# A change to a kernel

A Trainium2 kernel in raw Bass. Each change is traced through the code before it is run; then its result is given, and at the end why.

## The inputs

From the reference program:

~~~python
kernel_name = 'mk_lm_tower_d1_tok_ids1024_r4_6ead93'
~~~

The reference program's inputs, by name, type and shape:

~~~text
x: int32 [4, 1024]
L0_tok_emb_table: float32 [2000, 256]
L0_tok_Wq: float32 [4, 256, 64]
L0_tok_bq: float32 [4, 64]
L0_tok_Wk: float32 [4, 256, 64]
L0_tok_bk: float32 [4, 64]
L0_tok_Wv: float32 [4, 256, 64]
L0_tok_bv: float32 [4, 64]
L0_tok_Wf: float32 [256, 256]
L0_tok_bf: float32 [256]
L0_attn_Wq: float32 [256, 1024]
L0_attn_Wkv: float32 [256, 2048]
L0_attn_Wout: float32 [1024, 256]
L0_attn_b_out: float32 [256]
L0_attn_pos_emb: float32 [64, 64]
L0_ffn_router_w: float32 [8, 256]
L0_ffn_w1: float32 [8, 256, 1024]
L0_ffn_w2: float32 [8, 1024, 256]
~~~

## The kernel

This version passes the check below. Parts that the changes do not touch are left out, as marked.

~~~python
from contextlib import ExitStack
import concourse.bass as bass
from concourse import mybir
F32 = mybir.dt.float32
I32 = mybir.dt.int32
U32 = mybir.dt.uint32
ALU = mybir.AluOpType
ACT = mybir.ActivationFunctionType
AX = mybir.AxisListType.X
ds = bass.ds
P = 128
B, S, D = 4, 1024, 256
R = B * S
T = S // P
NT = R // P
KC = D // P
HB = 512
H1, DH = 4, 64
H2 = 16
NPAIR = B * H2 // 2
# ... lines 21 to 26 left out
    def __init__(self, eng, sem, base=0):
        self.eng, self.sem, self.base, self.n = eng, sem, base, 0
# ... lines 29 to 38 left out
        last = nc.vector.bn_stats(stats[:, i, :], x[:, i, :])
# ... lines 40 to 42 left out
        last = nc.vector.bn_aggr(mv[:, i, :], stats[:, i, :])
# ... lines 44 to 46 left out
        last = nc.vector.tensor_scalar(out[:, i, :], x[:, i, :], mv[:, i, 0:1], rstd[:, i:i + 1],
                                       ALU.subtract, ALU.mult)
    inc_last(last)
def token_stage(nc, keep, ids, emb, pos, wq, bq, wk, bk, wv, bv, wf, bf, b_out):
    with ExitStack() as ctx:
        def sb(name, shape, dt=F32):
            return ctx.enter_context(nc.sbuf_tensor(name, shape, dt))
        def sem(name):
            return ctx.enter_context(nc.semaphore(name))
        rows, hT = keep.rows, keep.hT
        ids_sb = sb("ids_sb", [P, NT], I32)
        pos_sb = sb("pos_sb", [P, T, D])
        wq_sb, wk_sb, wv_sb, wf_sb = (sb(n, [P, KC, D]) for n in ("wq1", "wk1", "wv1", "wf1"))
        bq_sb, bk_sb = sb("bq1", [P, 2]), sb("bk1", [P, 2])
        bv_sb, bf_sb = sb("bv1", [P, D]), sb("bf1", [P, D])
# ... lines 62 to 88 stand in the diff
        n_act = sum(j[3] == "act" for j in jobs)
        n_dve = len(jobs) - n_act
        nb = len(work)
        def done_before(j, who):
            return sum(k[3] == who for k in jobs[:j])
        def first(name):
            return next(j for j, k in enumerate(jobs) if k[0] == name)
        block = ctx.enter_context(nc.Block())
        @block.sync
        def _(sp):
            sp.dma_start(ids_sb[:, :], ids).then_inc(s_ids, 16)
            sp.dma_start(pos_sb[:, :, :], pos.rearrange("(t p) d -> p t d", p=P)).then_inc(s_w, 16)
            for dst, src in ((wq_sb, wq), (wk_sb, wk), (wv_sb, wv)):
                for h in range(H1):
                    sp.dma_start(dst[:, :, h * DH:(h + 1) * DH],
                                 src[h].rearrange("(c p) d -> p c d", p=P)).then_inc(s_w, 16)
            sp.dma_start(wf_sb[:, :, :], wf.rearrange("(c p) n -> p c n", p=P)).then_inc(s_w, 16)
            for dst, src in ((bq_sb, bq), (bk_sb, bk)):
                for g in range(2):
                    sp.dma_start(dst[:, g:g + 1], src[2 * g:2 * g + 2, :].rearrange("h (d o) -> (h d) o", o=1)).then_inc(s_w, 16)
            sp.dma_start(bv_sb[:, :], bv.rearrange("h d -> (h d)").partition_broadcast(P)).then_inc(s_w, 16)
            sp.dma_start(bf_sb[:, :], bf.partition_broadcast(P)).then_inc(s_w, 16)
            sp.dma_start(bout[:, :], b_out.partition_broadcast(P)).then_inc(s_w, 16)
        n_w = 16 * (1 + 3 * H1 + 1 + 4 + 3)
        @block.gpsimd
        def _(pool):
            pool.wait_ge(s_ids, 16)
            for t in range(NT):
                pool.indirect_dma_start(rows[:, t, :], None, emb,
                                        bass.IndirectOffsetOnAxis(ap=ids_sb[:, t:t + 1], axis=0)).then_inc(s_gather, 16)
# ... lines 119 to 124 stand in the diff
                dve_links = Count(dve, s_c, b * N_LINKS1)
                nc.vector.tensor_tensor(x[:, :, :], rows[:, ds(b * T, T), :], pos_sb[:, :, :], ALU.add).then_inc(s_x, 1)
                for t in range(T // 2):
                    dve.wait_ge(s_vp, b * n_dve + t + 1)
                    nc.vector.tensor_tensor(
                        v[:, 2 * t:2 * t + 2, :],
                        work[(first("v") + t) % nb][:, :].rearrange("p (a d) -> p a d", a=2),
                        bv_sb[:, :].rearrange("p (o d) -> p o d", o=1).to_broadcast([P, 2, D]),
                        ALU.add).then_inc(s_v, 1)
                dve.wait_ge(s_v, b * n_dve + T // 2)
                def head_max(h):
                    for t in range(T):
                        k = h * T + t
                        dve.wait_ge(s_score, b * H1 * T + k + 1)
                        nc.vector.reduce_max(mx[:, t:t + 1], score[k % 2][:, :], AX).then_inc(s_mx, 1)
                        dve.wait_ge(s_mx, b * H1 * T + k + 1)
                        nc.vector.tensor_scalar(nmx[:, h % 2, t:t + 1], mx[:, t:t + 1], -0.25, None, ALU.mult).then_inc(s_max, 1)
                def head_values(h):
                    dve.wait_ge(s_exp, b * H1 * T + (h + 1) * T)
                    dve_links.link(nc.vector.reciprocal(rsum[:, :], ssum[:, h % 2, :]))
# ... lines 145 to 161 stand in the diff
                        dve.wait_ge(s_root, b * 3 + i + 1)
                    layernorm_rows(nc, dve_links.link, done, src, dst, T, stats, mv, rstd, root, lambda: nc.vector.tensor_copy(rstd[:, 0:1], stats[:, T - 1, 0:1]))
                norm(0, z, z, lambda last: last.then_inc(s_zz, 1))
                dve.wait_ge(s_zz, b * 3 + 1)
# ... lines 166 to 176 stand in the diff
                                        bout[:, :].rearrange("p (o d) -> p o d", o=1).to_broadcast([P, T, D]), ALU.add)
                norm(2, z, z, lambda last: last.then_inc(s_zz, 1))
                dve.wait_ge(s_xT, (b + 1) * n_act)
                assert dve_links.n == N_LINKS1, dve_links.n
        @block.scalar
        def _(act):
            act.wait_ge(s_w, n_w)
            with act.Fori(0, B) as b:
                def empty(j, dst, func=ACT.Copy, **kw):
                    act.wait_ge(s_tr, b * n_act + done_before(j, "act") + 1)
                    nc.scalar.activation(dst, work[j % nb][:, :], func, **kw).then_inc(s_xT, 1)
                for j, (name, g, h, who) in enumerate(jobs[:first("zT")]):
                    half = slice(h * HB, (h + 1) * HB)
                    if name == "xT":
                        empty(j, xT[:, g, half])
# ... lines 192 to 207 stand in the diff
                root(0)
                for j, (name, g, h, who) in enumerate(jobs):
                    half = slice(h * HB, (h + 1) * HB)
                    if name == "zT":
                        empty(j, xT[:, g, half], ACT.Relu)
                root(1)
                root(2)
                for j, (name, g, h, who) in enumerate(jobs):
# ... lines 216 to 218 left out
        def _(pe):
            pe.wait_ge(s_w, n_w)
            with pe.Fori(0, B) as b:
                def bank(j):
                    k = j - nb
                    if k >= 0:
                        who = jobs[k][3]
                        pe.wait_ge(s_xT if who == "act" else s_v,
                                   b * (n_act if who == "act" else n_dve) + done_before(k, who) + 1)
                    return work[j % nb]
                def full(j, last):
                    last.then_inc(s_tr if jobs[j][3] == "act" else s_vp, 1)
                def transposes(j, src, c, h):
                    w = bank(j)
                    for i in range(4):
                        last = nc.tensor.transpose(w[:, i * P:(i + 1) * P],
# ... lines 235 to 242 stand in the diff
                        pe.wait_ge(s_xT, b * n_act + 2 * KC)
                        w = bank(j)
                        for c in range(KC):
                            last = nc.tensor.matmul(w[:, :], (wq_sb if name == "q" else wk_sb)[:, c, g * P:(g + 1) * P],
                                                    xT[:, c, h * HB:(h + 1) * HB], start=(c == 0), stop=(c == KC - 1))
                        full(j, last)
                    else:
                        w = bank(j)
                        for a in range(2):
                            for c in range(KC):
                                t = 2 * g + a
                                last = nc.tensor.matmul(w[:, a * D:(a + 1) * D], xT[:, c, t * P:(t + 1) * P],
# ... lines 255 to 283 stand in the diff
                        transposes(j, z, g, h)
                    elif name == "ff":
                        if g == 0:
                            pe.wait_ge(s_xT, b * n_act + 2 * KC + 8 + 2 * KC)
                        w = bank(j)
                        for a in range(2):
                            for c in range(KC):
                                t = 2 * g + a
                                last = nc.tensor.matmul(w[:, a * D:(a + 1) * D], xT[:, c, t * P:(t + 1) * P],
# ... lines 293 to 299 left out
PER, RISE = 5, 2
BLOCKS = (TMAX // RISE)
TAIL = BLOCKS * PER
# ... lines 303 to 321 left out
SLOTS = 4
# ... lines 323 to 331 left out
def cope_stage(nc, keep, a, saved):
    with ExitStack() as ctx:
        def sb(name, shape, dt=F32):
            return ctx.enter_context(nc.sbuf_tensor(name, shape, dt))
        def sem(name):
            return ctx.enter_context(nc.semaphore(name))
        rows, hT, ident = keep.rows, keep.hT, keep.ident
        w_in = sb("w_in", [P, 3, KC, P])
        wout = [sb(f"wout{s}", [P, D]) for s in range(SLOTS)]
# ... lines 341 to 362 left out
        bmax, tmax = sb("bmax", [P, T, 2]), sb("tmax", [P, T])
        shift = [sb(f"shift{i}", [P, T]) for i in range(2)]
        bm = sb("bm", [P, T])
        nmax = [sb(f"nmax{i}", [P, T]) for i in range(2)]
# ... lines 367 to 372 stand in the diff
        s_zero = sem("shift_row_zeroed")
        s_p, s_over, s_seen, s_relu = sem("p_ready"), sem("over_ready"), sem("p_checked"), sem("relu_ready")
        s_part, s_padd, s_dadd = sem("hinge_for_pool"), sem("hinge_added_by_pool"), sem("hinge_added_by_dve")
        s_gate = sem("gate_used")
# ... lines 377 to 379 left out
        def tail_jobs(s):
            return [("tail", s, i, "act") for i in range(3)] + [("ent", s, 0, "act")]
# ... lines 382 to 384 left out
        def body_jobs(m):
            first = [0, 2, 5, 8, 11, 14, 16, 16, 16]
            return range(first[m], first[m + 1])
        def slot_plan(s):
            nxt, nnxt = (s + 1) % SLOTS, (s + 2) % SLOTS
            plan = [[("row", s, h, "act") for h in range(2)] + [("tt", s, i, "act") for i in range(2)]
                    + [("body", nxt, i, "dve") for i in body_jobs(0)]]
            for m in range(1, GROUPS):
                g = [("sT", s, 2 * m + h, "act") for h in range(2)]
                if m == 1:
                    g += [("tt", s, i, "act") for i in (2, 3)]
                else:
                    g += [("PV", s, m - 2)]
                g += [("body", nxt, i, "dve") for i in body_jobs(m)]
# ... lines 399 to 405 stand in the diff
        pro_plan = [[j for js in pair_jobs(0) for j in js] + tail_jobs(0)]
        pro_plan += [[("body", 0, i, "dve") for i in body_jobs(m)] for m in range(GROUPS)]
        pro_plan[5][0:0] = tail_jobs(1)
        body_plan = [slot_plan(s) for s in range(SLOTS)]
        def is_job(x):
            return x[0] != "PV"
        pro = [j for g in pro_plan for j in g]
        turn = [j for p in body_plan for g in p for j in g if is_job(j)]
# ... lines 414 to 417 left out
        info = {}
# ... lines 419 to 430 left out
        n_turn = place("turn", turn, 0)
        assert [j[3] for j in pro[-NBANK:]] == [j[3] for j in turn[-NBANK:]]
        class Place:
            def __init__(self, eng, part, it):
                self.eng, self.part, self.it = eng, part, it
            def at(self, who, n, part=None):
                part = part or self.part
                if part == "pro":
                    return n
                return n_pro[who] + self.it * n_turn[who] + n
            def job(self, j):
                return info[(self.part, j)]
            def head(self, sem, s, per, n):
                n += s * per + (T if sem is s_pvm else 1 if sem in (s_copied, s_zero) else 0)
                assert n > 0
                self.eng.wait_ge(sem, n if self.part == "pro" else self.it * (SLOTS * per) + n)
        def pe_take(w, j):
# ... lines 448 to 451 left out
            who, n = prev[3], info[before][1]
            if part == w.part:
                w.eng.wait_ge(s_ra if who == "act" else s_rd, w.at(who, n))
            else:
                total = (n_pro if part == "pro" else n_turn)[who]
                w.eng.wait_ge(s_ra if who == "act" else s_rd, w.at(who, n - total))
            return bank[b]
        def pe_need(w, part, j):
            who, n = j[3], info[(part, j)][1]
            w.eng.wait_ge(s_ra if who == "act" else s_rd, w.at(who, n, part))
        def pe_job(w, j, b_of):
            kind, s, i, who = j
# ... lines 464 to 489 left out
            elif kind == "tt":
                part, half = divmod(i, 2)
# ... lines 492 to 504 left out
            last.then_inc(s_fa if who == "act" else s_fd, 1)
            return last
        block = ctx.enter_context(nc.Block())
        def pair_place(it, s):
            if s == 0:
                n = it * 2 + 1
            else:
                n = ((it + 1) % (NPAIR // 2)) * 2
            return n // (H2 // 2), n % (H2 // 2)
        @block.tensor
        def _(pe):
            pe.wait_ge(s_const, 16 * 3)
            pe.wait_ge(s_set, N_SET2)
            w = Place(pe, "pro", 0)
# ... lines 519 to 525 stand in the diff
            with pe.Fori(0, NPAIR // 2) as it:
                w = Place(pe, "turn", it)
                for s in range(SLOTS):
                    for gi, g in enumerate(body_plan[s]):
                        for j in g:
                            if j[0] == "PV":
                                m = j[2]
                                pe_need(w, "turn", ("sT", s, 2 * m + 1, "act") if m > 1 else ("tt", s, 2 * m + 1, "act"))
                                if m == 0:
                                    w.head(s_copied, s, 1, 0)
                                for h in range(2):
                                    last = nc.tensor.matmul(pv[:, h * HB:(h + 1) * HB], v1[s][:, m, :], ex[m % RING][:, h * HB:(h + 1) * HB],
# ... lines 538 to 540 left out
                            if j[0] == "row" and j[2] == 0:
                                w.head(s_m, s, 1, 1)
                            if j[0] == "tt" and j[2] == 0:
                                w.head(s_xt, s, 1, 1)
# ... lines 545 to 555 stand in the diff
                            pe_job(w, j, b_of)
        def act_read(w, j):
            b, n, _ = w.job(j)
            w.eng.wait_ge(s_fa, w.at("act", n))
            return bank[b]
        def act_job(w, j):
            kind, s, i, _ = j
            ps = act_read(w, j)
            half = slice(i % 2 * HB, (i % 2 + 1) * HB)
# ... lines 565 to 574 left out
            elif kind == "tail":
                t0, t1 = 3 * i, min(3 * i + 3, T)
                src = ps[:, 0:(t1 - t0) * TAIL].rearrange("p (t c) -> p t c", t=t1 - t0)
# ... lines 578 to 591 left out
            last.then_inc(s_ra, 1)
# ... lines 593 to 611 left out
        def act_hinges(w, s, m):
            for n in groups_of_hinges(m):
# ... lines 614 to 618 left out
                nc.scalar.activation(relu[n % N_RELU][:, 0:T * cols].rearrange("p (t c) -> p t c", t=T),
                                     above[:, :, a0 * PER:a1 * PER], ACT.Relu, bias=keep.minus[:, l:l + 1]).then_inc(s_relu, 1)
# ... lines 621 to 635 left out
        def _(act):
# ... lines 637 to 650 left out
            with act.Fori(0, NPAIR // 2) as it:
                w = Place(act, "turn", it)
                for s in range(SLOTS):
                    for gi, g in enumerate(body_plan[s]):
                        for j in g:
# ... lines 656 to 659 left out
                            if j[0] == "sT" and j[2] % 2 == 0:
                                m = j[2] // 2
                                w.head(s_pvm, s, T, m + 1 - RING)
                            if j[0] == "tail" and j[2] == 0:
                                w.head(s_gate, s, 1, 2)
                                w.head(s_seen, s, 3, 6)
# ... lines 666 to 672 stand in the diff
                                nc.scalar.activation(nsum[:, :], pv[:, :], ACT.Copy).then_inc(s_copied, 1)
                        act_hinges(w, s + 1, gi)
                        if gi == CHECK_AT:
                            act_check(w, s + 1)
                    tail_exp(w, s + 1)
        def low_of(tab, a0, a1, l):
            first = RISE * a0 + l
            return tab[:, :, first:RISE * (a1 - 1) + l + 1:RISE].rearrange("p t (a o) -> p t a o", o=1)\
# ... lines 681 to 683 left out
        def dve_first(w, s, part, link):
            e = s % 2
            if part == 0:
                w.eng.wait_ge(s_ra, after_ent(w, s))
                link(nc.vector.tensor_tensor(slope[:, :, 0:TMAX - 1], ent[e][:, :, 1:TMAX], ent[e][:, :, 0:TMAX - 1], ALU.subtract))
                if w.part == "turn":
                    w.head(s_seen, s, 3, 0)
                    w.head(s_over, s, 1, 0)
                link(nc.vector.tensor_tensor_scan(above[:, :, :].rearrange("p t c -> p (t c)"),
                                                  carry[:, :, :].rearrange("p t c -> p (t c)"),
                                                  gate[:, :, :].rearrange("p t c -> p (t c)"), 0.0, ALU.mult, ALU.add))
                nc.vector.scalar_tensor_tensor(above[:, :, :], above[:, :, :], 0.5,
                                               table[:, 0:1, :].to_broadcast([P, T, TAIL]), ALU.mult, ALU.add).then_inc(s_p, 1)
                link(nc.vector.tensor_tensor(bend[:, :, 1:TMAX], slope[:, :, 1:TMAX], slope[:, :, 0:TMAX - 1], ALU.subtract))
                w.head(s_p, s, 1, 1)
            else:
                link(nc.vector.tensor_tensor(blocks(gate, 0, BLOCKS), blocks(above, 0, BLOCKS), low_of(slope, 0, BLOCKS, 0), ALU.mult))
                nc.vector.tensor_tensor(f[e][:, :, :], f[e][:, :, :], gate[:, :, :], ALU.add).then_inc(s_gate, 1)
                w.head(s_gate, s, 1, 1)
                link(nc.vector.tensor_tensor(blocks(f[e], 0, BLOCKS), blocks(f[e], 0, BLOCKS), low_of(ent[e], 0, BLOCKS, 0), ALU.add))
# ... lines 704 to 711 left out
        def dve_hinges(w, s, m, link):
            for n in groups_of_hinges(m):
# ... lines 714 to 721 left out
                else:
                    link(nc.vector.tensor_tensor(by_block, by_block, low_of(bend, a0, a1, l), ALU.mult))
                    nc.vector.tensor_tensor(f[s % 2][:, :, a0 * PER:a1 * PER], f[s % 2][:, :, a0 * PER:a1 * PER],
                                            line.rearrange("p (t c) -> p t c", t=T), ALU.add).then_inc(s_dadd, 1)
                    w.head(s_dadd, s, N_DVE, OWN.index(n) + 1)
        def dve_full(w, j):
            b, n, _ = w.job(j)
            w.eng.wait_ge(s_fd, w.at("dve", n))
            return bank[b]
        def dve_job(w, j, rows_at=None):
# ... lines 732 to 738 left out
            elif kind == "out":
                for n in range(2):
                    row = rows[:, ds(rows_at[n], 1), :].rearrange("p o d -> p (o d)")
                    last = nc.vector.scalar_tensor_tensor(row, ps[:, n * D:(n + 1) * D], rcol[:, 2 * i + n:2 * i + n + 1], row,
                                                          ALU.mult, ALU.add)
            last.then_inc(s_rd, 1)
        def dve_last(w, s, link):
# ... lines 746 to 751 left out
            w.eng.wait_ge(s_rd, w.at("dve", w.job(("body", s % SLOTS, 2 * T - 1, "dve"))[1]))
# ... lines 753 to 760 left out
        def _(dve):
            for s in range(SLOTS):
                nc.vector.memset(q[s][DH:P, :], 0.0).then_inc(s_set, 1)
                nc.vector.memset(k[s][DH:P, :], 0.0).then_inc(s_ones, 1)
                nc.vector.memset(v1[s][:, :, DH:P], 1.0).then_inc(s_set, 1)
                nc.vector.memset(wout[s][DH:P, :], 0.0).then_inc(s_set, 1)
# ... lines 767 to 772 left out
            dve.wait_ge(s_ones, SLOTS + 2)
            for s in range(SLOTS):
                nc.vector.memset(k[s][DH:DH + 1, :], 1.0).then_inc(s_set, 1)
            nc.vector.memset(pick[DH:DH + 1, :], 1.0).then_inc(s_set, 1)
# ... lines 777 to 780 left out
            chain = Count(dve, s_c)
            for gi, g in enumerate(pro_plan):
                if gi:
# ... lines 784 to 786 left out
                    if gi <= 2:
                        dve_first(w, 0, gi - 1, chain.link)
                    dve_hinges(w, 0, gi - 1, chain.link)
            dve_last(w, 0, chain.link)
            assert chain.n == per_head, (chain.n, per_head)
            with dve.Fori(0, NPAIR // 2) as it:
                w = Place(dve, "turn", it)
# ... lines 794 to 804 stand in the diff
                    if s == 0:
                        dve.wait_ge(s_saved, 16)
                    for j in body_plan[s][-1]:
                        if j[0] == "sum":
                            dve_job(w, j)
                            w.eng.wait_ge(s_rd, w.at("dve", w.job(j)[1]))
                        elif j[0] == "out":
                            dve_job(w, j, [dve.snap(((it * 2 + s // 2) // (H2 // 2)) * T + 2 * j[2] + n) for n in range(2)])
# ... lines 813 to 815 left out
        def _(pool):
            def pool_hinges(w, s):
# ... lines 818 to 822 left out
                for i, n in enumerate(POOL):
# ... lines 824 to 828 left out
                    nc.gpsimd.tensor_tensor(pieces[:, :, cols], pieces[:, :, cols],
                                            relu[n % N_RELU][:, 0:T * (a1 - a0) * PER].rearrange("p (t c) -> p t c", t=T),
                                            ALU.add).then_inc(s_padd, 1)
# ... lines 832 to 837 left out
            with pool.Fori(0, NPAIR // 2) as it:
                w = Place(pool, "turn", it)
                for s in range(SLOTS):
                    pool_hinges(w, s + 1)
                    pool.wait_ge(s_ra, w.at("act", info[("turn", ("sT", s, 2 * T - 1, "act"))][1]))
                    z = zero[DH:DH + 1, 0:1].to_broadcast([1, S])
                    nc.gpsimd.tensor_tensor(q[s][DH:DH + 1, :], z, z, ALU.add).then_inc(s_zero, 1)
                    w.head(s_zero, s, 1, 1)
        def weights_used(s):
            if s == 2:
                return info[("turn", ("pv", 2, 1, "act"))][1]
            return info[("pro", ("pv", 0, 1, "act"))][1] - n_pro["act"]
        @block.sync
        def _(sp):
            sp.dma_start(saved.rearrange("(t p) d -> p t d", p=P), rows[:, :, :]).then_inc(s_saved, 16)
            sp.dma_start(pos[0:DH, :], a["L0_attn_pos_emb"]).then_inc(s_const, 16)
            sp.dma_start(table[:, :, :].rearrange("p a c -> p (a c)"), a["tables"].rearrange("a c -> (a c)").partition_broadcast(P)).then_inc(s_const, 16)
# ... lines 855 to 877 stand in the diff
        line = ctx.enter_context(nc.psum_tensor("line", [1, P], F32))
        low = ctx.enter_context(nc.sbuf_tensor("lowest", [1, 2], F32))
        s_line, s_low, s_is, s_flag = (ctx.enter_context(nc.semaphore(x)) for x in
                                       ("breach_in_line", "lowest_found", "breach_judged", "flag_set"))
        block = ctx.enter_context(nc.Block())
        @block.tensor
        def _(pe):
            nc.tensor.matmul(line[:, :], keep.excess[:, :], keep.ident[:, :], start=True, stop=True).then_inc(s_line, 1)
# ... lines 886 to 894 left out
def general_cope_stage(nc, keep, a, saved):
    with ExitStack() as ctx:
        def sb(name, shape, dt=F32):
            return ctx.enter_context(nc.sbuf_tensor(name, shape, dt))
        def sem(name):
            return ctx.enter_context(nc.semaphore(name))
        rows, hT, ident = keep.rows, keep.hT, keep.ident
        w_in, wout = sb("gw_in", [P, 3, KC, P]), sb("gwout", [P, D])
# ... lines 903 to 908 left out
        top, ntop, total, recip = (sb(n, [P, 1]) for n in ("gtop", "gntop", "gtotal", "grecip"))
        o, oT = sb("go", [P, P]), sb("goT", [P, P])
        bank = [ctx.enter_context(nc.psum_tensor(f"gbank{i}", [P, HB], F32)) for i in range(8)]
        s_const, s_w, s_set = sem("g_consts_in"), sem("g_weights_in"), sem("g_set")
# ... lines 913 to 919 left out
        CHAIN = 5 + 3 * (TMAX - 1) + 3
        @block.sync
        def _(sp):
            flag = sp.value_load(keep.flag[0:1, 0:1], min_val=0, max_val=1)
            with sp.If(flag == 1):
# ... lines 925 to 927 left out
                wq_r = a["L0_attn_Wq"].rearrange("(c p) n -> p c n", p=P)
                wkv_r = a["L0_attn_Wkv"].rearrange("(c p) n -> p c n", p=P)
                with sp.Fori(0, B) as b:
                    with sp.Fori(0, PB) as hp:
                        col = sp.snap(hp * P)
                        colv = sp.snap(hp * P + H2 * DH)
                        sp.wait_ge(s_add, (b * PB + hp) * T)
                        sp.dma_start(w_in[:, 0, :, :], wq_r[:, :, ds(col, P)]).then_inc(s_w, 16)
                        sp.dma_start(w_in[:, 1, :, :], wkv_r[:, :, ds(col, P)]).then_inc(s_w, 16)
                        sp.dma_start(w_in[:, 2, :, :], wkv_r[:, :, ds(colv, P)]).then_inc(s_w, 16)
                        sp.dma_start(wout[:, :], a["L0_attn_Wout"][ds(col, P), :]).then_inc(s_w, 16)
# ... lines 939 to 941 left out
        def _(pe):
            flag = pe.value_load(keep.flag[0:1, 0:1], min_val=0, max_val=1)
            with pe.If(flag == 1):
                pe.wait_ge(s_const, 48)
                with pe.Fori(0, B) as b:
                    with pe.Fori(0, PB) as hp:
                        pe.wait_ge(s_w, (b * PB + hp) * 64 + 64)
# ... lines 949 to 958 left out
                        with pe.Fori(0, T) as i:
                            pe.wait_ge(s_vc, (b * PB + hp) + 1)
                            for e in range(2):
# ... lines 962 to 965 left out
                                nc.tensor.matmul(bank[2][:, 0:TMAX], qt[:, :], pos[:, :], start=True, stop=True).then_inc(s_sc, 1)
# ... lines 967 to 978 left out
                            nc.tensor.transpose(bank[6][:, 0:P], o[:, :], ident[:, :]).then_inc(s_at, 1)
                            pe.wait_ge(s_ac, m + 1)
                            nc.tensor.matmul(bank[7][:, 0:D], oT[:, :], wout[:, :], start=True, stop=True).then_inc(s_y, 1)
# ... lines 982 to 985 left out
        def _(act):
            flag = act.value_load(keep.flag[0:1, 0:1], min_val=0, max_val=1)
            with act.If(flag == 1):
                with act.Fori(0, B) as b:
                    with act.Fori(0, PB) as hp:
                        act.wait_ge(s_pj, (b * PB + hp) + 1)
                        for h in range(2):
                            half = slice(h * HB, (h + 1) * HB)
# ... lines 994 to 1003 left out
                        with act.Fori(0, T) as i:
                            for e in range(2):
                                n = ((b * PB + hp) * T + i) * 2 + e
                                act.wait_ge(s_oc, n)
                                nc.scalar.activation(qt[:, :], q[e][:, ds(i * P, P)], ACT.Copy).then_inc(s_qt, 1)
                                act.wait_ge(s_sc, n + 1)
                                for h in range(2):
                                    half = slice(h * HB, (h + 1) * HB)
                                    nc.scalar.activation(gate[:, half], bank[h][:, :], ACT.Tanh, scale=0.5)
                                    nc.scalar.activation(f[:, half], bank[h][:, :], ACT.Copy)
                                nc.scalar.activation(ent[:, :], bank[2][:, 0:TMAX], ACT.Copy).then_inc(s_cp, 1)
                                act.wait_ge(s_f, n + 1)
                                nc.scalar.activation(prob[:, :], f[:, :], ACT.Exp, bias=ntop[:, :], accum_out=total[:, :]).then_inc(s_ex, 1)
# ... lines 1017 to 1021 left out
                                nc.scalar.activation(o[:, e * DH:(e + 1) * DH], bank[5][:, 0:DH], ACT.Copy).then_inc(s_oc, 1)
                            m = (b * PB + hp) * T + i
                            act.wait_ge(s_at, m + 1)
                            nc.scalar.activation(oT[:, :], bank[6][:, 0:P], ACT.Copy).then_inc(s_ac, 1)
# ... lines 1026 to 1028 left out
        def _(dve):
            flag = dve.value_load(keep.flag[0:1, 0:1], min_val=0, max_val=1)
            with dve.If(flag == 1):
# ... lines 1032 to 1034 left out
                with dve.Fori(0, B) as b:
                    with dve.Fori(0, PB) as hp:
                        with dve.Fori(0, T) as i:
                            for e in range(2):
                                n = ((b * PB + hp) * T + i) * 2 + e
                                dve.wait_ge(s_cp, n + 1)
                                chain = Count(dve, s_c, n * CHAIN)
# ... lines 1042 to 1062 left out
                            at = dve.snap(b * T + i)
                            dve.wait_ge(s_y, m + 1)
                            nc.vector.tensor_tensor(rows[:, ds(at, 1), :].rearrange("p o d -> p (o d)"),
                                                    rows[:, ds(at, 1), :].rearrange("p o d -> p (o d)"), bank[7][:, 0:D], ALU.add).then_inc(s_add, 1)
            with dve.Else():
                dve.nop()
def route_stage(nc, keep, a, xp):
    with ExitStack() as ctx:
        def sb(name, shape, dt=F32):
            return ctx.enter_context(nc.sbuf_tensor(name, shape, dt))
        def sem(name):
            return ctx.enter_context(nc.semaphore(name))
# ... lines 1075 to 1087 left out
        before, total = sb("before", [P, NT, E]), sb("total", [P, NT, E])
# ... lines 1089 to 1094 left out
        work = [ctx.enter_context(nc.psum_tensor(f"work3_{i}", [P, HB], F32)) for i in range(4)]
# ... lines 1096 to 1098 left out
        s_n, s_tr, s_nT, s_log = sem("n3_ready"), sem("transposed3"), sem("nT3_ready"), sem("logits_ready")
# ... lines 1100 to 1124 left out
        def _(dve):
            dve.wait_ge(s_set, 4)
            links = 8
            with dve.Fori(0, B) as b:
                chain = Count(dve, s_c, b * links)
# ... lines 1130 to 1134 left out
                layernorm_rows(nc, chain.link, lambda last: last.then_inc(s_n, 1), n, n, T, stats, mv, rstd, root,
# ... lines 1136 to 1159 left out
            chain = Count(dve, s_c, B * links)
            nc.vector.tensor_tensor(both[:, :, :], hot[0][:, :, :], hot[1][:, :, :], ALU.add).then_inc(s_sel, 1)
# ... lines 1162 to 1177 left out
        def _(act):
            with act.Fori(0, B) as b:
                act.wait_ge(s_var, b + 1)
                nc.scalar.activation(rstd[:, :], mv[:, :, 1], ACT.Sqrt, bias=keep.eps[:, :]).then_inc(s_root, 1)
                for i in range(4):
                    c, h = divmod(i, 2)
                    act.wait_ge(s_tr, b * 4 + i + 1)
                    nc.scalar.activation(nT[:, c, h * HB:(h + 1) * HB], work[i][:, :], ACT.Copy).then_inc(s_nT, 1)
# ... lines 1186 to 1211 left out
def expert_stage(nc, keep, a, xp, yp):
    with ExitStack() as ctx:
        def sb(name, shape, dt=F32):
            return ctx.enter_context(nc.sbuf_tensor(name, shape, dt))
        def sem(name):
            return ctx.enter_context(nc.semaphore(name))
        CR = NR // E
        CT = CR // P
        x = [sb(f"x4_{i}", [P, CT, D]) for i in range(2)]
        xT = sb("xT4", [P, KC, CR])
# ... lines 1222 to 1227 left out
        py = [ctx.enter_context(nc.psum_tensor(f"py{i}", [P, HB], F32)) for i in range(3)]
        s_in = [sem(f"expert_in{i}") for i in range(2)]
        s_tr, s_xT, s_h, s_g, s_y, s_ys, s_out = (sem("x_transposed"), sem("xT_ready"), sem("h_ready4"), sem("gelu_ready"),
# ... lines 1231 to 1236 left out
        def _(sp):
            def load(e, i):
                at = slice(e, e + 1) if isinstance(e, int) else ds(e, 1)
# ... lines 1240 to 1309 left out
def combine_stage(nc, keep, yp, out):
    with ExitStack() as ctx:
# ... lines 1312 to 1314 left out
        s_sum, s_first, s_out = (ctx.enter_context(nc.semaphore(x)) for x in ("summed", "first_added", "out_written"))
# ... lines 1316 to 1325 left out
        def _(dve):
            for t in range(NT):
                dve.wait_ge(s_got[t % RG], 32 * (t // RG + 1))
                row = keep.rows[:, t, :]
# ... lines 1330 to 1340 left out
def program(nc, a, out, dbg=None):
    with ExitStack() as ctx:
        def sb(name, shape, dt=F32):
            return ctx.enter_context(nc.sbuf_tensor(name, shape, dt))
        keep = Keep()
        keep.ident = sb("ident", [P, P])
        keep.eps = sb("eps", [P, 1])
        keep.excess = sb("excess", [P, 1])
        keep.minus = sb("minus", [P, 32])
        keep.flag = sb("flag", [1, 1], I32)
        keep.rows = sb("rows", [P, NT, D])
        with nc.sbuf_tensor("hT", [P, KC, R], F32) as keep.hT:
# ... lines 1353 to 1361 left out
            if dbg:
                with nc.semaphore("dbgs") as s, nc.Block() as block:
# ... lines 1364 to 1369 left out
        keep.place = sb("place", [P, TOPK, NT], I32)
        keep.weight = sb("weight", [P, TOPK, NT])
# ... lines 1372 to 1377 left out
def constants(nc, keep):
    with nc.semaphore("zeros_set") as s_zero, nc.semaphore("const_set") as s_set, nc.Block() as block:
# ... lines 1380 to 1388 left out
def kernel(**inputs):
# ... lines 1390 to 1412 left out
    if DEBUG:
        dbg = {"rows": nc.dram_tensor("dbg_rows", [R, D], F32, kind="ExternalOutput").ap(),
               "hT": nc.dram_tensor("dbg_hT", [P, KC, R], F32, kind="ExternalOutput").ap(),
# ... lines 1416 to 1420 left out
~~~

## The check

Each version is built for the chip and then run in the instruction-level simulator with its race detector on. The run must end, and the outputs must be finite and agree with the reference within bounds. A version can fail by a data race, a semaphore race, a deadlock, NaN or inf, wrong values, a read of memory that it has not written, or a refusal by the build. The simulator fills memory that was never written with NaN and refuses most reads of bytes that still belong to an earlier tile.

## Change 1, to the kernel above

~~~diff
--- before.py
+++ after.py
@@ -62,27 +62,30 @@
         bout = sb("bout", [P, D])
         x = sb("x1", [P, T, D])
         xT = sb("xT1", [P, KC, S])
-        qT, kT = sb("qT1", [P, 2, S]), sb("kT1", [P, 2, S])
+        qT = sb("qT1", [P, 2, S])
+        kT = sb("kT1", [P, H1, S])
         v = sb("v1", [P, T, D])
         vs = sb("vs1", [P, 2, T, DH])
         probs = sb("probs1", [P, 2, T, S])
-        z = sb("z1", [P, T, D])
+        z = x
         mx, nmx = sb("mx1", [P, T]), sb("nmx1", [P, 2, T])
         ssum, rsum = sb("ssum1", [P, 2, T]), sb("rsum1", [P, T])
         stats, mv, rstd = sb("stats1", [P, T, 6]), sb("mv1", [P, T, 2]), sb("rstd1", [P, T])
-        work = [ctx.enter_context(nc.psum_tensor(f"work1_{i}", [P, HB], F32)) for i in range(3)]
+        work = [ctx.enter_context(nc.psum_tensor(f"work1_{i}", [P, HB], F32)) for i in range(2)]
         score = [ctx.enter_context(nc.psum_tensor(f"score1_{i}", [P, S], F32)) for i in range(2)]
-        zp = ctx.enter_context(nc.psum_tensor("zp1", [P, HB], F32))
+        zp = ctx.enter_context(nc.psum_tensor("zp1", [P, S], F32))
         s_w, s_ids, s_gather = sem("weights_in"), sem("ids_in"), sem("rows_gathered")
         s_x, s_tr, s_xT = sem("x_ready"), sem("work_full_for_act"), sem("work_copied_by_act")
         s_vp, s_v = sem("work_full_for_dve"), sem("work_read_by_dve")
         s_score, s_mx, s_max, s_exp = sem("score_ready"), sem("max_found"), sem("minus_max_ready"), sem("exp_ready")
-        s_vs, s_z, s_zread = sem("scaled_v_ready"), sem("z_ready"), sem("z_read")
+        s_vs, s_z, s_zc = sem("scaled_v_ready"), sem("key_tile_multiplied"), sem("zp_copied")
+        s_zeros = sem("k_zeros_set")
         s_zz, s_var, s_root, s_c = sem("zn_ready"), sem("var_ready"), sem("root_ready"), sem("dve_chain1")
         s_h = sem("h_ready")
         jobs = ([("xT", c, h, "act") for c in range(KC) for h in range(2)]
                 + [(n, g, h, "act") for n in ("q", "k") for g in range(2) for h in range(2)]
                 + [("v", t, 0, "dve") for t in range(T // 2)]
+                + [("back", g, h, "dve") for g in range(2) for h in range(2)]
                 + [("zT", c, h, "act") for c in range(KC) for h in range(2)]
                 + [("ff", t, 0, "dve") for t in range(T // 2)]
                 + [("hT", c, h, "act") for c in range(KC) for h in range(2)])
@@ -119,6 +122,9 @@
             pool.wait_ge(s_gather, 16 * NT)
         @block.vector
         def _(dve):
+            for h in range(H1):
+                other = DH * (1 - h % 2)
+                nc.vector.memset(kT[other:other + DH, h, :], 0.0).then_inc(s_zeros, 1)
             dve.wait_ge(s_w, n_w)
             dve.wait_ge(s_gather, 16 * NT)
             with dve.Fori(0, B) as b:
@@ -145,17 +151,16 @@
                     nc.vector.tensor_tensor(
                         vs[:, h % 2, :, :], v[:, :, h * DH:(h + 1) * DH],
                         rsum[:, :].rearrange("p (t o) -> p t o", o=1).to_broadcast([P, T, DH]), ALU.mult).then_inc(s_vs, 1)
-                def head_z(h):
-                    dve.wait_ge(s_z, b * H1 + h + 1)
-                    nc.vector.tensor_tensor(z[:, :, h * DH:(h + 1) * DH], zp[:, :].rearrange("p (t d) -> p t d", t=T),
-                                            x[:, :, h * DH:(h + 1) * DH], ALU.add).then_inc(s_zread, 1)
                 for h in range(H1):
                     head_max(h)
-                    if h >= 1:
-                        head_z(h - 1)
                     head_values(h)
-                head_z(H1 - 1)
-                dve.wait_ge(s_zread, (b + 1) * H1)
+                for g in range(2):
+                    for h in range(2):
+                        j = first("back") + 2 * g + h
+                        dve.wait_ge(s_vp, b * n_dve + done_before(j, "dve") + 1)
+                        nc.vector.tensor_tensor(z[:, 4 * h:4 * h + 4, g * P:(g + 1) * P], work[j % nb][:, :].rearrange("p (t d) -> p t d", t=4),
+                                                x[:, 4 * h:4 * h + 4, g * P:(g + 1) * P], ALU.add).then_inc(s_v, 1)
+                dve.wait_ge(s_v, b * n_dve + done_before(first("zT"), "dve"))
                 def norm(i, src, dst, done):
                     def root(last):
                         last.then_inc(s_var, 1)
@@ -166,11 +171,11 @@
                 dve_links.link(nc.vector.tensor_tensor(
                     v[:, :, :], z[:, :, :], bf_sb[:, :].rearrange("p (o d) -> p o d", o=1).to_broadcast([P, T, D]), ALU.add))
                 for t in range(T // 2):
-                    dve.wait_ge(s_vp, b * n_dve + T // 2 + t + 1)
+                    dve.wait_ge(s_vp, b * n_dve + done_before(first("ff") + t, "dve") + 1)
                     nc.vector.tensor_tensor(v[:, 2 * t:2 * t + 2, :], v[:, 2 * t:2 * t + 2, :],
                                             work[(first("ff") + t) % nb][:, :].rearrange("p (a d) -> p a d", a=2),
                                             ALU.add).then_inc(s_v, 1)
-                dve.wait_ge(s_v, b * n_dve + T)
+                dve.wait_ge(s_v, (b + 1) * n_dve)
                 norm(1, v, z, lambda last: last.then_inc(s_zz, 1))
                 dve.wait_ge(s_zz, b * 3 + 2)
                 nc.vector.tensor_tensor(rows[:, ds(b * T, T), :], z[:, :, :],
@@ -192,16 +197,23 @@
                     elif name == "q":
                         empty(j, qT[:, g, half], ACT.Identity, bias=bq_sb[:, g:g + 1])
                     elif name == "k":
-                        empty(j, kT[:, g, half], ACT.Identity, bias=bk_sb[:, g:g + 1])
+                        act.wait_ge(s_tr, b * n_act + done_before(j, "act") + 1)
+                        for e in range(2):
+                            at = slice(e * DH, (e + 1) * DH)
+                            last = nc.scalar.activation(kT[at, 2 * g + e, half], work[j % nb][at, :], ACT.Identity, bias=bk_sb[at, g:g + 1])
+                        last.then_inc(s_xT, 1)
                 for h in range(H1):
-                    if h >= 2:
-                        act.wait_ge(s_z, b * H1 + h - 1)
                     for t in range(T):
                         k = h * T + t
                         act.wait_ge(s_max, b * H1 * T + k + 1)
+                        if h >= 2:
+                            act.wait_ge(s_z, b * 2 * T + t + 1)
                         nc.scalar.activation(probs[:, h % 2, t, :], score[k % 2][:, :], ACT.Exp,
                                              bias=nmx[:, h % 2, t:t + 1], scale=0.25,
                                              accum_out=ssum[:, h % 2, t:t + 1]).then_inc(s_exp, 1)
+                for g in range(2):
+                    act.wait_ge(s_z, b * 2 * T + (g + 1) * T)
+                    nc.scalar.activation(xT[:, g, :], zp[:, :], ACT.Copy).then_inc(s_zc, 1)
                 def root(i):
                     act.wait_ge(s_var, b * 3 + i + 1)
                     nc.scalar.activation(rstd[:, :], mv[:, :, 1], ACT.Sqrt, bias=keep.eps[:, :]).then_inc(s_root, 1)
@@ -235,8 +247,7 @@
                                                    src[:, 4 * h + i, c * P:(c + 1) * P], keep.ident[:, :])
                     full(j, last)
                 pe.wait_ge(s_x, b + 1)
-                pe.wait_ge(s_xT, b * n_act)
-                for j, (name, g, h, who) in enumerate(jobs[:first("zT")]):
+                for j, (name, g, h, who) in enumerate(jobs[:first("back")]):
                     if name == "xT":
                         transposes(j, x, g, h)
                     elif name in "qk":
@@ -255,29 +266,46 @@
                                                         wv_sb[:, c, :], start=(c == 0), stop=(c == KC - 1))
                         full(j, last)
                 pe.wait_ge(s_xT, b * n_act + 2 * KC + 8)
-                def scores(h):
-                    g, o = h // 2, DH * (h % 2)
+                def scores(h, t):
+                    k = h * T + t
+                    if k >= 2:
+                        pe.wait_ge(s_exp, b * H1 * T + k - 1)
+                    for n in range(2):
+                        last = nc.tensor.matmul(score[k % 2][:, n * HB:(n + 1) * HB], kT[:, h, t * P:(t + 1) * P],
+                                                qT[:, h // 2, n * HB:(n + 1) * HB], start=True, stop=True)
+                    last.then_inc(s_score, 1)
+                def products(t):
+                    for n in range(2):
+                        for e in range(2):
+                            last = nc.tensor.matmul(zp[e * DH:(e + 1) * DH, n * HB:(n + 1) * HB], vs[:, e, t, :],
+                                                    probs[:, e, t, n * HB:(n + 1) * HB], start=(t == 0), stop=(t == T - 1))
+                    last.then_inc(s_z, 1)
+                def back(g):
+                    pe.wait_ge(s_zc, b * 2 + g + 1)
+                    for h in range(2):
+                        j = first("back") + 2 * g + h
+                        w = bank(j)
+                        for i in range(4):
+                            t = 4 * h + i
+                            last = nc.tensor.transpose(w[:, i * P:(i + 1) * P], xT[:, g, t * P:(t + 1) * P], keep.ident[:, :])
+                        full(j, last)
+                pe.wait_ge(s_zeros, H1)
+                for h in range(2):
                     for t in range(T):
-                        k = h * T + t
-                        if k >= 2:
-                            pe.wait_ge(s_exp, b * H1 * T + k - 1)
-                        for n in range(2):
-                            last = nc.tensor.matmul(score[k % 2][:, n * HB:(n + 1) * HB], kT[o:o + DH, g, t * P:(t + 1) * P],
-                                                    qT[o:o + DH, g, n * HB:(n + 1) * HB], start=True, stop=True)
-                        last.then_inc(s_score, 1)
-                def products(h):
-                    pe.wait_ge(s_vs, b * H1 + h + 1)
-                    pe.wait_ge(s_zread, b * H1 + h)
-                    for s in range(T):
-                        for t in range(T):
-                            last = nc.tensor.matmul(zp[:, s * DH:(s + 1) * DH], probs[:, h % 2, t, s * P:(s + 1) * P],
-                                                    vs[:, h % 2, t, :], start=(t == 0), stop=(t == T - 1))
-                    last.then_inc(s_z, 1)
-                for h in range(H1):
-                    scores(h)
-                    if h >= 1:
-                        products(h - 1)
-                products(H1 - 1)
+                        scores(h, t)
+                scores(2, 0)
+                pe.wait_ge(s_vs, b * H1 + 2)
+                for t in range(1, T):
+                    scores(2, t)
+                    products(t - 1)
+                products(T - 1)
+                for t in range(T):
+                    scores(3, t)
+                back(0)
+                pe.wait_ge(s_vs, b * H1 + 4)
+                for t in range(T):
+                    products(t)
+                back(1)
                 pe.wait_ge(s_zz, b * 3 + 1)
                 for j, (name, g, h, who) in enumerate(jobs):
                     if name == "zT":
@@ -367,6 +395,7 @@
         bank = [ctx.enter_context(nc.psum_tensor(f"bank{i}", [P, HB], F32)) for i in range(NBANK)]
         pv = ctx.enter_context(nc.psum_tensor("pv", [P, S], F32))
         s_const, s_w = sem("consts_in"), sem("pair_weights_in")
+        s_wo = sem("output_weights_in")
         s_set, s_ones = sem("memsets_done"), sem("ones_set")
         s_fa, s_fd = sem("bank_full_for_act"), sem("bank_full_for_dve")
         s_ra, s_rd = sem("bank_read_by_act"), sem("bank_read_by_dve")
@@ -399,7 +428,8 @@
                 if s % 2 == 0 and 1 <= m <= 4:
                     g += pair_jobs(nnxt)[m - 1]
                 if m == GROUPS - 1:
-                    g += [("PV", s, m - 1), ("PV", s, m)] + tail_jobs(nnxt)
+                    tails = tail_jobs(nnxt)
+                    g += tails[:3] + [("PV", s, m - 1), ("PV", s, m)] + tails[3:]
                     g += [("sum", s, 0, "dve")] + [("out", s, i, "dve") for i in range(4)]
                 plan.append(g)
             return plan
@@ -519,7 +549,7 @@
             for g in pro_plan:
                 for j in g:
                     if j[0] == "pq" and j[2] == 0:
-                        pe.wait_ge(s_w, 80)
+                        pe.wait_ge(s_w, 48)
                     if j[0] == "tail" and j[2] == 0:
                         pe_need(w, "pro", ("pk", 0, 1, "act"))
                     pe_job(w, j, 0)
@@ -545,11 +575,13 @@
                             if j[0] == "sT" and j[2] == 2:
                                 pe_need(w, "turn", ("row", s, 1, "act"))
                             if j[0] == "pq" and j[2] == 0:
-                                pe.wait_ge(s_w, it * (2 * 80) + 80 * (2 + s // 2))
+                                pe.wait_ge(s_w, it * (2 * 48) + 48 * (2 + s // 2))
                             if j[0] == "tail" and j[2] == 0:
                                 if s % 2 == 0:
                                     pe_need(w, "turn", ("pk", (s + 2) % SLOTS, 1, "act"))
                                 w.head(s_zero, s, 1, 0)
+                            if j[0] == "out" and j[2] == 0:
+                                pe.wait_ge(s_wo, it * (2 * 32) + 32 * (1 + s // 2))
                             if j[0] == "sum":
                                 w.head(s_copied, s, 1, 1)
                             b_of = pe.snap(pair_place(it, s)[0]) if j[0] in ("pq", "pk", "pv") else 0
@@ -666,7 +698,7 @@
                             if j[0] == "tt" and j[2] == 2:
                                 w.eng.wait_ge(s_ra, w.at("act", w.job(("sT", s, 3, "act"))[1]))
                             act_job(w, j)
-                            if j[0] == "sT" and j[2] == 2 * T - 1:
+                            if j[0] == "tail" and j[2] == 2:
                                 w.head(s_pvm, s, T, T)
                                 n = info[("turn", ("out", (s - 1) % SLOTS, 3, "dve"))][1]
                                 act.wait_ge(s_rd, w.at("dve", n if s else n - n_turn["dve"]))
@@ -794,11 +826,13 @@
                 for s in range(SLOTS):
                     chain = Count(dve, s_c, it * (SLOTS * per_head) + (s + 1) * per_head)
                     for gi, g in enumerate(body_plan[s]):
+                        if gi == 0:
+                            dve_first(w, s + 1, 0, chain.link)
                         for j in g:
                             if j[0] == "body":
                                 dve_job(w, j)
-                        if gi < 2:
-                            dve_first(w, s + 1, gi, chain.link)
+                        if gi == 1:
+                            dve_first(w, s + 1, 1, chain.link)
                         dve_hinges(w, s + 1, gi, chain.link)
                         if gi == GROUPS - 2:
                             dve_last(w, s + 1, chain.link)
@@ -855,23 +889,26 @@
             sp.dma_start(keep.minus[:, :], a["minus"].partition_broadcast(P)).then_inc(s_const, 16)
             wq_r = a["L0_attn_Wq"].rearrange("(c p) n -> p c n", p=P)
             wkv_r = a["L0_attn_Wkv"].rearrange("(c p) n -> p c n", p=P)
-            def pair(col, odd, s):
-                for e, at in enumerate((col, odd)):
-                    sp.dma_start(wout[s + e][0:DH, :], a["L0_attn_Wout"][ds(at, DH), :]).then_inc(s_w, 16)
-                for x, src, o in ((0, wq_r, 0), (1, wkv_r, 0), (2, wkv_r, H2 * DH)):
-                    c = col + o
-                    sp.dma_start(w_in[:, x, :, :], src[:, :, ds(c, P)] if not isinstance(c, int) else src[:, :, c:c + P]).then_inc(s_w, 16)
-            pair(0, DH, 0)
+            def pair_weights(col):
+                for x, src, c in ((0, wq_r, col), (1, wkv_r, col), (2, wkv_r, col + H2 * DH)):
+                    sp.dma_start(w_in[:, x, :, :], src[:, :, ds(c, P)]).then_inc(s_w, 16)
+            def out_weights(even, odd, s):
+                for e, at in enumerate((even, odd)):
+                    sp.dma_start(wout[s + e][0:DH, :], a["L0_attn_Wout"][ds(at, DH), :]).then_inc(s_wo, 16)
+            pair_weights(0)
+            out_weights(0, DH, 0)
             with sp.Fori(0, NPAIR // 2) as it:
                 w = Place(sp, "turn", it)
                 for s in (0, 2):
                     _, hp = pair_place(it, s)
                     col, odd = sp.snap(hp * P), sp.snap(hp * P + DH)
                     sp.wait_ge(s_ra, w.at("act", weights_used(s)))
-                    n = info[("turn", ("out", (s + 3) % SLOTS, 3, "dve"))][1]
-                    sp.wait_ge(s_rd, w.at("dve", n if s else n - n_turn["dve"]))
-                    pair(col, odd, (s + 2) % SLOTS)
+                    pair_weights(col)
+                    sp.wait_ge(s_ra, w.at("act", info[("turn", ("row", s, 1, "act"))][1]))
+                    out_weights(col, odd, (s + 2) % SLOTS)
             sp.wait_ge(s_saved, 16)
+            sp.wait_ge(s_wo, 32 * (NPAIR + 1))
+            sp.wait_ge(s_w, 48 * (NPAIR + 1))
 N_SET2 = 4 * SLOTS + 5 + 2
 def verdict_stage(nc, keep):
     with ExitStack() as ctx:
~~~

### Trace

1. Hunks in order.
 - Hunk 1: `kT` becomes `[P, H1, S]`, `z = x`, `work` 3→2 banks, `zp` 1→2 banks, `s_zread` becomes `s_zc`, `s_zeros` is added, four "back" DVE jobs.
 - Hunk 2: DVE memsets half of each `kT[:, h]`.
 - Hunk 3: `head_z` replaced by the "back" adds from `work`.
 - Hunk 4: `ff` counts via `done_before`.
 - Hunk 5: ACT writes `kT` in halves, waits `s_z` per tile, copies `zp` into `xT`.
 - Hunks 6-7: PE drops `pe.wait_ge(s_xT, b * n_act)`; new `scores`, `products`, `back`.
 - Hunks 8-9: `s_wo` added; tails move before the last two PVs.
 - Hunks 10-11: `s_w` counts 80→48; PE waits `s_wo` at "out".
 - Hunk 12: the `nsum` copy moves to after tail 2.
 - Hunk 13: `dve_first` part 0 moves before the group-0 body jobs.
 - Hunk 14: SP splits `pair` into `pair_weights` and `out_weights`, with new waits.

2. Space. `kT` grows 8→16 KiB per partition and `z` gives back 8 KiB, so SBUF is unchanged. PSUM is `work` 2 + `score` 2×2 + `zp` 2 = 8 banks, exactly the eight there are. Closed.

3. Job counts: xT 0-3, q/k 4-11, v 12-15, back 16-19, zT 20-23, ff 24-27, hT 28-31, so `n_act` = 20 and `n_dve` = 12. With nb = 2, `bank(16)` waits for job 14: `s_v >= 12b+3`. `bank(18)` waits for job 16: 12b+5. `bank(20)` waits for job 18: 12b+7. DVE increments `s_v` 4 (v) + 4 (back) + 4 (ff) = 12. Consistent.

4. Does dropping `pe.wait_ge(s_xT, b * n_act)` leave banks 0 and 1 unguarded at the next trip? `pe.wait_ge(s_x, b + 1)` remains. DVE increments `s_x` only after its own `dve.wait_ge(s_xT, (b + 1) * n_act)` of the previous trip, so all hT copies are done. The same chain covers `z = x`: the hT transposes of `z` finish before `x` is rewritten.

5. `kT`: for h = 1, `other` = 0, and ACT writes `kT[64:128, 1, half]` with `bk_sb[at, ...]`; the halves are disjoint and together full. PE waits `s_zeros` to 4 and `s_xT` to 20b+12 before the scores. The zero half cancels the other head's `qT` rows, so the values hold. The first of the two ACT writes carries no increment, but ScalarE's queue is strict FIFO and the second one does.

6. `products`: `vs[:, e, t, :]` is 128×64 and lands in `zp[64e:64e+64]`. The two accumulation groups in one bank lie in different quadrants. The Trainium skill's PSUM page says `first_mm` clears bits over the bank × the quadrants written, so the start at e = 1 leaves e = 0 alone. The two n values are different banks. Closed.

7. PE/ACT cycle? `scores(2,0)` is k = 16 and waits `s_exp` 15. `s_vs` 2 needs `s_exp` 16, which has no `s_z` wait behind it. Then `scores(2,1)` and `products(0)` make `s_z` 1, `exp(2,0)` runs, and `scores(2,2)` waits `s_exp` 17, already enabled. At t = 7, `scores(2,7)` waits 22 = `exp(2,5)`, which needs `products(5)`, issued at t = 6. `back(0)` waits `s_zc` 1, which follows the h = 3 exps, whose scores are already issued. No cycle.

8. Overwrites: `head_values(2)` rewrites `vs[:, 0]` only after `s_exp` 24, and `exp(2,7)` waited `s_z` 8, all pair-0 products. `zp` restarts for pair 1 after `back(0)` waited for the copy. `xT[:, g]` is overwritten after the v matmuls, which precede the products on PE. The "back" layout is 4 tiles × 128 columns, matching `z[:, 4h:4h+4, g*P:(g+1)*P]`. Closed.

9. Cope reorder: PE issues tails 0-2, PV, PV, ent. ACT, after tail 2, waits `s_pvm` T, copies `nsum`, then does ent. PE never needs ent before PV, and `sum` waits for `s_copied`. DVE's `dve_first(s+1, 0)` now waits for an ent issued at the end of slot s-1, ahead of that slot's outs. No cycle in the printed lines; the body of `dve_job` for "body" is left out.

10. `s_w`: 3 DMAs = 48 per pair. PE waits 48, then 96 (it 0, s 0), 144 (s 2). Can a later pair's increments meet an earlier wait? `pair_weights(col)` follows `s_ra` at `weights_used(s)`, at or after the ACT read of the earlier pair's last pv. PE reached that only after its wait on the whole earlier 48. So one pair is in flight at a time. Closed.

11. `s_wo`: 2 DMAs = 32 per set. The prologue issues set 0 into `wout[0]`, `wout[1]`. At it 0, s 0, SP issues set 1 into `wout[2]`, `wout[3]` after `s_ra` reaches `("row", 0, 1)`. PE's first wait is `it * (2 * 32) + 32 * (1 + s // 2)` = 32, at "out" of slot 0, the last group of the slot. Row jobs are the first group. So set 1 may start before anyone has observed `s_wo >= 32`.

12. Does anything else prove set 0 landed before set 1 is issued? SP's waits in between are on `s_ra` only: the prologue pv (behind `s_w` 48) and row(0,1). Neither depends on `s_wo`. The old code put `wout` in the same 80 that PE waited on at pq, and that ordered it. The Trainium skill's DMA page says completion is not FIFO per issuing engine, and that two DMAs in flight sharing one semaphore can let a wait pass before the earlier one has landed.

13. With numbers: set 0's first DMA gives 16, its second has given 8 of 16, and set 1's early increments give 8: `s_wo` = 32. The same repeats: at it 0, s 2, set 2 goes out after row(2,1), while PE waits for 64 only at out(2), later. At it 1, s 0, set 3 goes out before the wait for 96. Every `s_wo` wait has the next set's 32 increments unordered against it.

14. Is the overwrite of `wout` itself safe? Set 1's targets were last read by out(3) of the previous trip, before row(0) on in-order PE; set 2's by out(1), before row(2). Yes. The final count 32 × 33 matches 1 + 2 × 16 sets.

15. Weighing: the token stage and the reordering close. The one doubt is `s_wo`: a wait for 32 with set 1's increments unordered against it. It is structural, independent of timing, and first arises in slot 0 of the cope stage. A missing data order on `wout` would follow from the same ambiguity, so the semaphore race should be reported first. A detector that treats one queue's DMAs as ordered would let it pass; the forecast is a semaphore race.

Verdict before the run: it fails with a semaphore race (chance of passing: 27 in 100).

### Result

The version passed the check.

## Why change 1 passed

A near version was refused by the build:

~~~text
AssertionError: ran out of SBUF while allocating tensor z1 (dt.float32[128, 8, 256]); need 8192B, have 8128B (base=221216, top=229344)
  line 1455, in kernel: program(nc, aps, out, dbg)
  line 1391, in program: token_stage(nc, keep, a["ids"], a["L0_tok_emb_table"], a["pos"], a["L0_tok_Wq"], a["L0_tok_bq"],
  line 70, in token_stage: z = sb("z1", [P, T, D])
  line 53, in sb: return ctx.enter_context(nc.sbuf_tensor(name, shape, dt))
~~~

From that version to this one:

~~~diff
--- before.py
+++ after.py
@@ -68,5 +68,5 @@
         vs = sb("vs1", [P, 2, T, DH])
         probs = sb("probs1", [P, 2, T, S])
-        z = sb("z1", [P, T, D])
+        z = x
         mx, nmx = sb("mx1", [P, T]), sb("nmx1", [P, 2, T])
         ssum, rsum = sb("ssum1", [P, 2, T]), sb("rsum1", [P, T])
~~~

The place that the near version's message names is SBUF in the token stage. The code makes `kT` `[P, H1, S]` instead of `[P, 2, S]`: 8192 bytes more per partition. `z = x` gives 8192 back. The near version kept `z = sb("z1", [P, T, D])`, which is 8 × 256 × 4 = 8192 bytes. The message says "need 8192B, have 8128B", 64 bytes short. With the alias, the later tensors (`mx` to `rstd`, 480 bytes by their shapes) start at that same base of 221216 and fit, as they did in the passing kernel. The deciding rule, that allocations must end by `top=229344`, comes from the message.

The alias must also keep the values. The "back" add reads and writes the same slice of `x`, after the xT transposes. The next trip rewrites `x` only after `dve.wait_ge(s_xT, (b + 1) * n_act)`, when the hT copies that follow the transposes of `z` are done.

The run reported no race on `s_wo`. The printed lines still issue the second `out_weights` without an observed 32, and the Trainium skill's DMA page warns about two DMAs in flight on one semaphore. Whether a chip would read `wout` early is not run.

The trace in hindsight. Steps 11 to 13 and 15 led to the wrong forecast. They found that `out_weights(col, odd, (s + 2) % SLOTS)` may be issued before PE's `pe.wait_ge(s_wo, it * (2 * 32) + 32 * (1 + s // 2))`, and assumed that the checker would report it. The order of issue is right, but PE has by then waited on `s_w` at pq for weights that `sp` issues after the set about to be read, so the DMA page's warning is not shown to apply. Both sets are issued by `sp` alone, and step 15 named the alternative, a detector that orders one queue's DMAs, then ranked it lower. That such ordering is what let it pass is likely, not shown.

Step 2 found the place that mattered: +8 KiB for `kT`, −8 KiB for `z`. It did not show how little room remained. The passing kernel already held `z1` and the small tensors, so a net zero at that point is enough to fit. Steps 3, 4, 6, 7 and 8 recount correctly.

To carry over. When a change enlarges one buffer and aliases another to pay for it, sum both in bytes and trace every read and rewrite of the alias across the loop's trips. Keep a chip hazard apart from a forecast of what the checker reports.
